# A change to a kernel

A Trainium2 kernel in raw Bass. Each change is traced through the code before it is run; then its result is given, and at the end why.

## The inputs

From the reference program:

~~~python
kernel_name = 'mk_hybrid_d1_jaxref_r4_8a3b77'
~~~

The reference program's inputs, by name, type and shape:

~~~text
L0_attn_a_x: float32 [8, 1024, 256]
L0_attn_a_Wq: float32 [256, 256]
L0_attn_a_Wk: float32 [256, 256]
L0_attn_a_Wv: float32 [256, 256]
L0_attn_a_Wo: float32 [256, 256]
L0_attn_b_maa_x: float32 [256]
L0_attn_b_maa_w: float32 [256]
L0_attn_b_maa_k: float32 [256]
L0_attn_b_maa_v: float32 [256]
L0_attn_b_maa_r: float32 [256]
L0_attn_b_maa_g: float32 [256]
L0_attn_b_maa_w1: float32 [256, 160]
L0_attn_b_maa_w2: float32 [5, 32, 256]
L0_attn_b_Wr: float32 [256, 256]
L0_attn_b_Wk: float32 [256, 256]
L0_attn_b_Wv: float32 [256, 256]
L0_attn_b_Wo: float32 [256, 256]
L0_attn_b_gate_w1: float32 [256, 64]
L0_attn_b_gate_w2: float32 [64, 256]
L0_attn_b_time_decay: float32 [256]
L0_attn_b_decay_w1: float32 [256, 64]
L0_attn_b_decay_w2: float32 [64, 256]
L0_attn_b_u: float32 [4, 64]
L0_attn_b_ln_g: float32 [256]
L0_attn_b_ln_b: float32 [256]
L0_ffn_w_gate: int32 [768, 256]
L0_ffn_w_up: int32 [768, 256]
L0_ffn_w_down: int32 [256, 768]
~~~

## The kernel

This version passes the check below. Parts that the changes do not touch are left out, as marked.

~~~python
import concourse.bass as bass
from concourse import mybir
from contextlib import ExitStack
NB, T, D = 8, 1024, 256
NT = T // 128
HALF = 512
NC = D // 128
NH, DH = 16, 16
HG = 4
NG = NH // HG
HID = 768
NM = HID // 128
DMIX, NMIX = 32, 5
DLOW = 64
WH = 64
NEG = -1.0e38
RING = 6
# ... lines 18 to 23 stand in the diff
    return [(j, f) for j in range(NT) for f in (0, 1) if 128 * j < HALF * (f + 1)]
def max_pieces():
    out = []
    for i in range(NT):
# ... lines 28 to 32 left out
DIAG_UNITS = [len(UNITS) * g + u for g in range(NG) for u, (j, f) in enumerate(UNITS) if 128 * j >= HALF * f]
# ... lines 34 to 48 left out
def psum_plan():
    p = []
    def add(b, kind, ns, who):
        p.extend(((b, kind, i), who) for i in ns)
    def ffn(b, k):
# ... lines 54 to 60 left out
        if k == 1:
            if b + 1 < NB:
                add(b + 1, "ln0", (0, 1), "act")
            add(b, "ln2", (0, 1), "act")
        elif b + 1 < NB:
# ... lines 66 to 72 left out
    for b in range(NB):
        nxt = b + 1 if b + 1 < NB else None
        def ahead(kind, ns, who):
            if nxt is not None:
                add(nxt, kind, ns, who)
        for t in range(NSC + DELAY):
            if t < NSC:
                add(b, "max", (t,), "dve")
            if t in V_AT:
                add(b, "v", (2 + V_AT.index(t),), "act")
# ... lines 83 to 86 left out
        add(b, "o", range(3), "dve")
        add(b, "ln1", (0, 1), "dve")
        add(b, "o", (3,), "dve")
        ffn(b, 1)
# ... lines 91 to 99 stand in the diff
        add(b, "gateh", (0, 1), "act")
        ahead("qk", (2, 3), "dve")
        add(b, "mix", range(12, 16), "dve")
        add(b, "w", range(4), "act")
        add(b, "r", range(4), "act")
        add(b, "mix", range(16, 20), "dve")
# ... lines 106 to 115 left out
        ahead("qk", (4, 5), "dve")
        add(b, "zt", (0, 1), "act")
        add(b, "ob", (0, 1), "dve")
        ahead("qk", (6, 7), "dve")
# ... lines 120 to 126 left out
NTH = {key: n for n, (key, _) in enumerate(PLAN)}
_seen = {"act": 0, "dve": 0}
RANK = []
for _, _who in PLAN:
    _seen[_who] += 1
    RANK.append(_seen[_who])
def build(nc, x_in, w_at, cs, b_vec, b_mat, ffn_w, consts, out):
# ... lines 134 to 137 left out
    with ctx:
        def sb(name, shape, dt=f32):
            return ctx.enter_context(nc.sbuf_tensor(name, shape, dt))
        sems = []
        def sem(name):
            s = ctx.enter_context(nc.semaphore(name))
            sems.append(s)
            return s
        xres = sb("xres", [128, NT, D])
        xT = sb("xT", [128, NC, 1 + T])
        attn = sb("attn", [128, NT, HG, 128])
        xn = attn[:, :, :, :].rearrange("p i g t -> p i (g t)")[:, :, 0:D]
        spare = attn[:, :, :, :].rearrange("p i g t -> p i (g t)")[:, :, D:2 * D]
        rope = sb("rope", [128, 2, T])
        wqkv = sb("wqkv", [128, NC, 3 * D])
        wo = sb("wo", [128, NG, D])
        wgu = sb("wgu", [128, NC, 2 * HID], f32r)
        wd = sb("wd", [128, NM, D], f32r)
        wide_row = sb("wide_row", [128, 128])
# ... lines 157 to 163 stand in the diff
        vec = sb("vec", [128, 8, NC])
        ident = sb("ident", [128, 128])
        identb = sb("identb", [128, 128], bf16)
        causal = sb("causal", [128, 128], bf16)
        sumT = sb("sumT", [128, 2, HALF])
        recip = sb("recip", [128, 2, HALF // 32])
        lmask = sb("lmask", [128, LEVELS, 64], i32)
        dmask = sb("dmask", [128, 128], i32)
        half_neg = sb("half_neg", [128, 8])
        stats = sb("stats", [128, NT, 6])
        mv = sb("mv", [128, NT, 2])
        rstd = sb("rstd", [128, NT])
        mxp = sb("mxp", [128, 2, HG, 12])
        augf = sb("augf", [128, HG * NT])
        aug = sb("aug", [128, 3, HG, NT], bf16)
        augT = sb("augT", [96, 2, 128], bf16)
        stats0 = sb("stats0", [128, NT, 6])
        mv0 = sb("mv0", [128, NT, 2])
        rstd0 = sb("rstd0", [128, NT])
        gst = sb("gst", [128, 8, 6])
        gmv = sb("gmv", [128, 2, 8, 2])
        grs = sb("grs", [128, 2, 8])
        ARENA_AT = -(-nc.sbuf_base // 32) * 32
        ARENA = 125 * 256
        arena = sb("arena", [128, ARENA])
        def region(first, n, dt=f32):
            assert first + n <= ARENA
            a = arena[:, first:first + n]
            return a if dt == f32 else a.bitcast(dt)
        def rounded(name, first, shape):
            assert first + shape[1] * shape[2] <= ARENA
            return nc.alloc_sbuf_tensor_at(name, shape, f32r, offset=ARENA_AT + 4 * first)
        def ct(a):
            return a.rearrange("p (c t) -> p c t", c=NC)
        HIGH = 16384
        LAST = ARENA - 2048
        x0T = ct(region(LAST, 2048))
        qst = region(0, 8192, bf16).rearrange("p (h t) -> p h t", h=NH)
        kst = region(8192, 8192, bf16).rearrange("p (h t) -> p h t", h=NH)
        pt = region(HIGH, 6144).rearrange("p (u h t) -> p u h t", u=3, h=HG)
        vp = region(HIGH + 6144, 4096).rearrange("p (i h d) -> p i h d", i=NT, h=NH)
        rden = region(HIGH + 10240, 1024).rearrange("p (f t) -> p f t", f=2)
        xh = rounded("xh", HIGH, [128, NC, T])
        xl = rounded("xl", HIGH + 2048, [128, NC, T])
        turn = region(HIGH + 4096, 512 * TURNS).rearrange("p (r t) -> p r t", r=TURNS)
        hh = rounded("hh", HIGH + 4096 + 512 * TURNS, [128, SLOTS, HALF])
        hl = rounded("hl", HIGH + 4096 + 512 * (TURNS + SLOTS), [128, SLOTS, HALF])
        assert HIGH + 4096 + 512 * (TURNS + 2 * SLOTS) <= LAST
        xx = ct(region(0, 2048))
# ... lines 213 to 218 stand in the diff
        ku = ct(region(11264, 2048))
        tot = ct(region(13312, 2048))
        turned_half = [region(15360 + 512 * k, 512).rearrange("p (a n) -> p a n", a=2) for k in (0, 1)]
        xf = region(HIGH, 4096).rearrange("p (b c t) -> p b c t", b=2, c=NC)
        A = region(HIGH, 4096).rearrange("p (c n h t) -> p c n h t", c=NC, n=NT, h=2)
        qd = region(HIGH + 4096, 4096).rearrange("p (c h t) -> p c h t", c=NC, h=2)
        gt = region(HIGH + 8192, 2048).rearrange("p (i n) -> p i n", i=NT)
        vt = region(HIGH + 10240, 2048).rearrange("p (i n) -> p i n", i=NT)
        spl = [region(at, 3072, bf16).rearrange("p (k s t) -> p k s t", k=4, s=3) for at in (HIGH + 8192, 12288)]
        S = region(HIGH + 12288, 1024).rearrange("p (c n j) -> p c n j", c=NC, n=NT)
        assert HIGH + 13312 <= LAST
        zT = xT[:, :, 1:1 + T]
        ta = [spare[:, 2 * k:2 * k + 2, :] for k in range(4)]
        parts = nc.dram_tensor("parts", (2, 2, 3, DH, NH // 2, T), bf16).ap()
        ones_dram = nc.dram_tensor("ones_dram", (3, NH, T), bf16).ap()
        PB = [ctx.enter_context(nc.psum_tensor(f"PB{i}", [128, 512], f32)) for i in range(8)]
        s_w = sem("weights_loaded")
        s_cast = sem("weights_cast")
        s_zero = sem("consts_zeroed")
# ... lines 238 to 241 left out
        filled = sem("psum_filled")
# ... lines 243 to 258 left out
        parts_out = [[sem(f"parts_out{m}_{k}") for k in range(4)] for m in (0, 1)]
# ... lines 260 to 267 left out
        attn_normed = sem("attn_normed")
        tanh_done = [sem("tanh_done1"), sem("tanh_done3")]
        x_high = [sem("x_high1"), sem("x_high3")]
        h_high = [sem("h_high1"), sem("h_high3")]
# ... lines 272 to 277 stand in the diff
        a_zeroed = sem("a_zeroed")
        ku_done = sem("ku_done")
        tot_done = sem("tot_done")
        q_updated = sem("q_updated")
# ... lines 282 to 295 left out
        def wait_filled(eng, b, kind, i):
            eng.wait_ge(filled, NTH[b, kind, i] + 1)
        def wait_emptied(eng, b, kind, i):
            n = NTH[b, kind, i]
            eng.wait_ge(emptied[PLAN[n][1]], RANK[n])
# ... lines 301 to 304 left out
        NW = 2 * NC * HID + NM * D
        WF_AT, WR_AT, ONES_AT = 20 * 1024, 10 * 1024, 26 * 1024
        FLAG_AT = WF_AT - 1
        wf = arena[:, WF_AT:WF_AT + NW]
# ... lines 309 to 314 stand in the diff
            def _(sp):
                def load(dst, src):
# ... lines 317 to 323 stand in the diff
                load(rope[:, 1, :], cs[1])
# ... lines 325 to 333 stand in the diff
                load(low2[DLOW:128, 1, :], b_mat[9])
                load(vec[:, :, :], b_vec[0].rearrange("p (k c) -> p k c", c=NC))
                for k in range(2):
                    load(lng[:, k, :], b_vec[1 + k].partition_broadcast(128))
                load(ident[:, :], consts[0][:, 0:128])
                load(arena[:, 8192:8320], consts[0][:, 128:256])
                load(lmask[:, :, :], consts[1][:, 0:448].rearrange("p (l t) -> p l t", l=LEVELS))
                load(dmask[:, :], consts[1][:, 448:576])
                ai = arena[:, :].bitcast(i32)
# ... lines 343 to 349 stand in the diff
                sp.dma_start(wgu[:, :, HID:2 * HID].bitcast(f32), up).then_inc(s_raw, 16)
                sp.dma_start(wd[:, :, :].bitcast(f32), down).then_inc(s_raw, 16)
                sp.wait_ge(s_split, 5)
# ... lines 353 to 374 stand in the diff
                dve.wait_ge(s_split, 2)
                dve.tensor_tensor(arena[:, 0:NW], wf, wr[:, 0, :].bitcast(f32), ALU.subtract).then_inc(s_split, 1)
                dve.wait_ge(s_split, 3)
                dve.tensor_scalar(arena[:, 0:NW], arena[:, 0:NW], 0.0, None, ALU.not_equal).then_inc(s_split, 1)
                dve.wait_ge(s_split, 4)
                dve.reduce_max(arena[:, FLAG_AT:FLAG_AT + 1], arena[:, 0:NW], axis=AX.X).then_inc(s_split, 1)
                dve.wait_ge(s_flag, 16)
                dve.reduce_max(arena[0:1, WR_AT - 1:WR_AT], wide_row[0:1, :], axis=AX.X).then_inc(s_split, 1)
                dve.wait_ge(s_split, 6)
                dve.tensor_copy(wide_flag[0:1, :], arena[0:1, WR_AT - 1:WR_AT])
                dve.tensor_copy(causal[:, :], arena[:, 8192:8320])
                dve.tensor_copy(identb[:, :], ident[:, :]).then_inc(s_cast, 1)
        def stack_loads(sp, p, m):
            heads = slice(8 * m, 8 * m + 8)
            for k in range(4):
                sp.wait_ge(parts_out[m][k], 48 * (p + 1))
            for run, (first, n) in enumerate(RUNS):
                for blk in range(first, first + n):
                    sp.dma_start(qst[DH * blk:DH * blk + DH, heads, :],
                                 parts[m, 0, run, :, :, :]).then_inc(stacked[m], 16)
            for first, n in RUNS:
                sp.dma_start(kst[DH * first:DH * (first + n), heads, :],
                             parts[m, 1, 0:n, :, :, :].rearrange("s d h t -> (s d) h t")).then_inc(stacked[m], 16)
            if m:
                sp.dma_start(kst[AUG:AUG + 3, :, :], ones_dram).then_inc(ones_loaded, 16)
# ... lines 400 to 403 left out
        with nc.Block() as block:
            @block.sync
            def _(sp):
                def rows(a, b, f):
                    return a[b, HALF * f:HALF * f + HALF, :].rearrange("(i p) c -> p i c", p=128)
                def x0_in(p):
                    for f in (0, 1):
                        sp.dma_start(x0[:, 4 * f:4 * f + 4, :], rows(x_in, p, f)).then_inc(x0_loaded[f], 16)
                def x_in_again(b):
                    for f in (0, 1):
                        if b:
                            sp.wait_ge(stored[f], 16 * b)
                        sp.dma_start(xres[:, 4 * f:4 * f + 4, :], rows(x_in, b, f)).then_inc(x_loaded[f], 16)
                def parts_store(p, es):
                    for e in es:
                        m, f, q = unit(e)
                        sp.wait_ge(lo_done, 8 * p + e + 1)
                        for s in range(3):
                            sp.dma_start(parts[m, q, s, :, :, HALF * f:HALF * f + HALF].rearrange("d h t -> h d t"),
# ... lines 423 to 425 left out
                stack_loads(sp, 0, 0)
                parts_store(0, range(4, 8))
                stack_loads(sp, 0, 1)
                for b in range(NB):
                    x_in_again(b)
                    for g in range(NG):
                        wait_emptied(sp, b, "aug", g)
                        for r in range(3):
                            sp.dma_start(qst[AUG + r:AUG + r + 1, HG * g:HG * g + HG, :],
                                         augT[32 * r:32 * r + 32, g % 2, :]).then_inc(aug_loaded[g], 16)
# ... lines 436 to 441 stand in the diff
                        stack_loads(sp, b + 1, 0)
                        parts_store(b + 1, range(4, 8))
                        stack_loads(sp, b + 1, 1)
                    for f in (0, 1):
                        sp.wait_ge(resid[3], 4 * b + 2 * f + 2)
                        sp.dma_start(rows(out, b, f), xres[:, 4 * f:4 * f + 4, :]).then_inc(stored[f], 16)
                for f in (0, 1):
                    sp.wait_ge(stored[f], 16 * NB)
            @block.gpsimd
            def _(pool):
# ... lines 452 to 460 left out
                for b in range(NB):
                    ahead = b + 1 < NB
# ... lines 463 to 489 left out
                    def h_low_part(k, s, e):
                        pool.wait_ge(h_high[s], 2 * NM * b + e + 1)
                        pool.tensor_tensor(hl[:, e % SLOTS, :], turn[:, e % TURNS, :], hh[:, e % SLOTS, :].bitcast(f32),
                                           ALU.subtract).then_inc(h_low[s], 1)
                    for e in range(2 * NM):
                        h_low_part(1, 0, e)
                        if e == 1 and ahead:
                            ln_scale(0, b + 1, 0)
                        if e == 9:
                            ln_scale(2, b, 0)
                    ln_scale(2, b, 1)
                    pool.memset(qd[0:64, :, 1, :], 0.0).then_inc(qd_zeroed, 1)
# ... lines 502 to 513 stand in the diff
                    for l in range(LEVELS):
                        if l:
                            pool.wait_ge(tot_done, LEVELS * b + l)
                        dst = tot[:, :, at_:at_ + n]
                        s2 = src.rearrange("p c (n a) -> p c n a", a=2)
# ... lines 519 to 533 left out
                    for n in range(4):
# ... lines 535 to 546 left out
                        pool.tensor_tensor(z, z, lng[:, 1:2, :].broadcast_to([128, 2, D]), ALU.add).then_inc(gn_chain, 1)
# ... lines 548 to 554 left out
            def _(act):
                def x0T_copy(p, f):
                    for n in (2 * f, 2 * f + 1):
                        wait_filled(act, p, "ln0", n)
                        act.activation(x0T[:, n % 2, HALF * f:HALF * f + HALF], bank(p, "ln0", n)[:, :],
                                       ACT.Copy).then_inc(act_emptied, 1)
                def high(p, e):
                    act.wait_ge(roped, 8 * p + e + 1)
                    act.activation(halves(spl[e // 4][:, e % 4, 0, :]), ta[e % 4], ACT.Copy).then_inc(hi_done, 1)
                def mid(p, e):
                    act.wait_ge(rem_done, 8 * p + e + 1)
                    act.activation(halves(spl[e // 4][:, e % 4, 1, :]), ta[e % 4], ACT.Copy).then_inc(mid_done, 1)
# ... lines 567 to 575 left out
                for b in range(NB):
                    ahead = b + 1 < NB
# ... lines 578 to 582 left out
                    for n in range(4):
                        wait_filled(act, b, "v", n)
                        act.activation(vp[:, 2 * n:2 * n + 2, :, 0:DH],
                                       bank(b, "v", n)[:, :].rearrange("p (i h d) -> p i h d", i=2, h=NH),
                                       ACT.Copy).then_inc(act_emptied, 1)
                    def pv_out(g):
                        act.wait_ge(pv_units, (NG * b + g + 1) * len(UNITS))
                        for f in (0, 1):
                            act.activation(attn[:, 4 * f:4 * f + 4, g, :],
                                           PB[6 + f][:, :].rearrange("p (i t) -> p i t", i=4),
                                           ACT.Copy).then_inc(pv_copied, 1)
# ... lines 594 to 605 left out
                    def xT_copy(ns):
                        for n in ns:
                            f, c = n // 2, n % 2
                            wait_filled(act, b, "ln2", n)
                            act.activation(xT[:, c, 1 + HALF * f:1 + HALF * f + HALF], bank(b, "ln2", n)[:, :],
                                           ACT.Copy).then_inc(act_emptied, 1)
                    def ffn(k, s):
                        def x_parts(ns):
                            for n in ns:
                                f, c = n // 2, n % 2
                                wait_filled(act, b, f"ln{k}", n)
                                act.activation(xh[:, c, HALF * f:HALF * f + HALF], bank(b, f"ln{k}", n)[:, :],
                                               ACT.Copy).then_inc(x_high[s], 1)
                        def h_part(e):
# ... lines 620 to 622 left out
                            act.activation(hh[:, e % SLOTS, :], turn[:, e % TURNS, :], ACT.Copy).then_inc(h_high[s], 1)
# ... lines 624 to 636 left out
                    if ahead:
                        x0T_copy(b + 1, 0)
                    xT_copy((0, 1))
                    def lora_out(ns):
                        for n in ns:
                            l, f = n % 2, n // 2
# ... lines 643 to 648 stand in the diff
                        high(b + 1, 0)
                        high(b + 1, 1)
                    lora_out((2, 3))
                    if ahead:
# ... lines 653 to 659 left out
                    hidden_out("dech", 64)
                    if ahead:
                        x0T_copy(b + 1, 1)
                    hidden_out("gateh", 0)
                    if ahead:
                        high(b + 1, 2)
                        high(b + 1, 3)
                    for n in range(4):
                        c, f = n % 2, n // 2
                        w = wdec[:, c, HALF * f:HALF * f + HALF]
                        wait_filled(act, b, "w", n)
                        act.activation(w, bank(b, "w", n)[:, :], ACT.Exp, bias=vec[:, 6, c:c + 1]).then_inc(decay_exp, 1)
                        act.wait_ge(decay_exp, 4 * b + n + 1)
                        act.activation(w, w, ACT.Exp, scale=-1.0).then_inc(act_emptied, 1)
                    act.wait_ge(qd_zeroed, 2 * b + 2)
                    for n in range(4):
                        c, f = n % 2, n // 2
                        wait_filled(act, b, "r", n)
                        act.activation(qd[0:64, c, 0, HALF * f:HALF * f + HALF], bank(b, "r", n)[0:64, :], ACT.Copy)
                        act.activation(qd[64:128, c, 1, HALF * f:HALF * f + HALF], bank(b, "r", n)[64:128, :],
                                       ACT.Copy).then_inc(act_emptied, 1)
                    if ahead:
                        mid(b + 1, 2)
                        mid(b + 1, 3)
                    for n in range(4):
                        c, f = n % 2, n // 2
                        wait_filled(act, b, "k", n)
                        act.activation(kk[:, c, HALF * f:HALF * f + HALF], bank(b, "k", n)[:, :],
                                       ACT.Copy).then_inc(act_emptied, 1)
                    if ahead:
                        for k in range(4):
                            act.wait_ge(parts_out[0][k], 48 * (b + 2))
                    for n in range(4):
                        wait_filled(act, b, "vb", n)
                        act.activation(vt[:, 2 * n:2 * n + 2, :], bank(b, "vb", n)[:, :].rearrange("p (i n) -> p i n", i=2),
                                       ACT.Copy).then_inc(act_emptied, 1)
                    for n in range(4):
                        wait_filled(act, b, "g", n)
                        act.activation(gt[:, 2 * n:2 * n + 2, :], bank(b, "g", n)[:, :].rearrange("p (i n) -> p i n", i=2),
                                       ACT.Copy).then_inc(act_emptied, 1)
                    for n in range(4):
                        wait_filled(act, b, "kt", n)
                        act.activation(kn[:, n // 2, 4 * (n % 2):4 * (n % 2) + 4, :],
                                       bank(b, "kt", n)[:, :].rearrange("p (n i) -> p n i", n=4),
                                       ACT.Copy).then_inc(act_emptied, 1)
                    for n in range(4):
                        f, c = n // 2, n % 2
                        wait_filled(act, b, "zt", n)
                        act.activation(zT[:, c, HALF * f:HALF * f + HALF], bank(b, "zt", n)[:, :],
                                       ACT.Copy).then_inc(act_emptied, 1)
                        if ahead and n % 2:
# ... lines 711 to 716 left out
            def _(dve):
# ... lines 718 to 723 left out
                def ln_norm(k, b, f, src, dst, v_, r_):
                    dve.wait_ge(ln_aggr[k], 8 * b + 4 * f + 4)
                    dve.wait_ge(ln_rstd[k], 2 * b + f + 1)
                    for i in range(4 * f, 4 * f + 4):
                        dve.tensor_scalar(dst[:, i, :], src[:, i, :], v_[:, i, 0:1], r_[:, i:i + 1],
                                          ALU.subtract, ALU.mult).then_inc(ln_out[k], 1)
# ... lines 730 to 736 left out
                def rotary(p, e):
                    f = e // 2 % 2
                    ps = halves(bank(p, "qk", e)[:, :])
                    cos, sin = (halves(rope[:, r, HALF * f:HALF * f + HALF]) for r in (0, 1))
                    main, turned = ta[e % 4], turned_half[e % 2]
                    if e >= 4:
                        dve.wait_ge(lo_done, 8 * p + e - 3)
                    if e >= 2:
                        dve.wait_ge(roped, 8 * p + e - 1)
                    wait_filled(dve, p, "qk", e)
                    dve.stream_shuffle(turned, ps, ROTATE).then_inc(rot_chain, 1)
                    dve.tensor_tensor(main, ps, cos, ALU.mult).then_inc(dve_emptied, 1)
                    dve.wait_ge(rot_chain, 16 * p + 2 * e + 1)
                    dve.tensor_tensor(turned, turned, sin, ALU.mult).then_inc(rot_chain, 1)
                    wait_emptied(dve, p, "qk", e)
                    dve.wait_ge(rot_chain, 16 * p + 2 * e + 2)
                    dve.tensor_tensor(main, main, turned, ALU.add).then_inc(roped, 1)
                def remainder(p, e):
                    dve.wait_ge(hi_done, 8 * p + e + 1)
                    dve.tensor_tensor(ta[e % 4], ta[e % 4], halves(spl[e // 4][:, e % 4, 0, :]),
                                      ALU.subtract).then_inc(rem_done, 1)
                def low(p, e):
                    dve.wait_ge(mid_done, 8 * p + e + 1)
                    dve.tensor_tensor(halves(spl[e // 4][:, e % 4, 2, :]), ta[e % 4], halves(spl[e // 4][:, e % 4, 1, :]),
                                      ALU.subtract).then_inc(lo_done, 1)
                def pair(what, p, e):
                    what(p, e)
                    what(p, e + 1)
# ... lines 765 to 767 left out
                for e in (0, 2, 4, 6):
                    pair(rotary, 0, e)
                    pair(remainder, 0, e)
                    pair(low, 0, e)
                for b in range(NB):
                    ahead = b + 1 < NB
# ... lines 774 to 821 left out
                    for g in range(NG):
# ... lines 823 to 835 left out
                        dve.scalar_tensor_tensor(out=af, in0=mg[:, :, 0:8], scalar=-1.0, in1=aug[:, 0, :, :],
                                                 op0=ALU.mult, op1=ALU.subtract).then_inc(aug_chain, 1)
# ... lines 838 to 840 left out
                        dve.tensor_tensor(af, af, aug[:, 1, :, :], ALU.subtract).then_inc(aug_chain, 1)
# ... lines 842 to 847 left out
                    def x_low(k, s, ns):
                        for n in ns:
                            f, c = n // 2, n % 2
                            cols = slice(HALF * f, HALF * f + HALF)
                            dve.wait_ge(x_high[s], 4 * b + n + 1)
                            dve.tensor_tensor(xl[:, c, cols], bank(b, f"ln{k}", n)[:, :], xh[:, c, cols].bitcast(f32),
                                              ALU.subtract).then_inc(dve_emptied, 1)
# ... lines 855 to 873 left out
                    def ffn(k, s):
                        for e in range(2 * NM):
                            if e == 2:
                                x_low(k, s, (2, 3))
                                if k == 1 and ahead:
# ... lines 879 to 885 left out
                            if e == 4 and k == 1 and ahead:
# ... lines 887 to 889 left out
                    def differences(n):
                        f, c = n // 2, n % 2
                        cols = slice(HALF * f, HALF * f + HALF)
                        now = xT[:, c, 1 + HALF * f:1 + HALF * f + HALF]
                        wait_emptied(dve, b, "ln2", n)
                        dve.tensor_tensor(xx[:, c, cols], xT[:, c, cols], now, ALU.subtract).then_inc(xx_done, 1)
                        dve.wait_ge(xx_done, 4 * b + n + 1)
                        dve.scalar_tensor_tensor(out=xxx[:, c, cols], in0=xx[:, c, cols], scalar=vec[:, 0, c:c + 1],
                                                 in1=now, op0=ALU.mult, op1=ALU.add).then_inc(xxx_done, 1)
                    def mixed(n):
                        mi, f, c = n // 4, n // 2 % 2, n % 2
                        cols = slice(HALF * f, HALF * f + HALF)
                        if mi == 2:
                            wait_filled(dve, b, "dech", 1)
                        if mi == 3:
                            wait_filled(dve, b, "gateh", 1)
                        if mi == 4:
                            wait_filled(dve, b, "r", 3)
                        wait_filled(dve, b, "mix", n)
                        fi = MIX_ORDER[mi]
                        dve.scalar_tensor_tensor(out=xf[:, mi % 2, c, cols], in0=bank(b, "mix", n)[:, :],
                                                 scalar=vec[:, 1 + fi, c:c + 1], in1=xx[:, c, cols],
                                                 op0=ALU.add, op1=ALU.mult).then_inc(dve_emptied, 1)
                    differences(0)
                    differences(1)
                    down(1, 2)
# ... lines 916 to 927 stand in the diff
                                x0_means(b + 1, 1)
                            if n == 3:
                                pair(low, b + 1, 0)
                            if n == 7:
                                x0_norm(b + 1, 1)
                            if n == 11:
                                pair(rotary, b + 1, 2)
                            if n == 15:
                                pair(remainder, b + 1, 2)
                    if ahead:
                        pair(low, b + 1, 2)
# ... lines 939 to 949 left out
                    for l in range(LEVELS):
                        m = 1 << l
                        tm = wdec if l == 0 else tot[:, :, 1024 - 1024 // (m // 2):1024 - 1024 // m]
                        for c in range(NC):
# ... lines 954 to 964 left out
                            for h in (0, 1):
                                p = slice(64 * h, 64 * h + 64)
# ... lines 967 to 985 left out
                    for n in range(4):
# ... lines 987 to 997 left out
                        dve.tensor_tensor(z.rearrange("p i (h j) -> p i h j", j=WH),
                                          bank(b, "y", n)[:, :].rearrange("p (i h j) -> p i h j", i=2, j=WH),
                                          gmv[:, n % 2, :, 0:1].rearrange("p (i h) a -> p i h a", i=2).broadcast_to([128, 2, 4, WH]),
                                          ALU.subtract).then_inc(dve_emptied, 1)
                        wait_emptied(dve, b, "y", n)
                        dve.tensor_tensor(z, z, lng[:, 0:1, :].broadcast_to([128, 2, D]), ALU.mult).then_inc(gn_lng, 1)
                    if ahead:
                        pair(rotary, b + 1, 4)
                    for n in range(4):
                        if n == 2 and ahead:
                            pair(rotary, b + 1, 6)
                        if n == 3:
                            if ahead:
                                pair(remainder, b + 1, 6)
                            x_low(3, 1, (0, 1))
                        residual("ob", n, 2)
                        if n == 0 and ahead:
                            pair(remainder, b + 1, 4)
                        if n == 1 and ahead:
                            pair(low, b + 1, 4)
                        if n % 2:
                            ln_half(3, n // 2)
                    if ahead:
                        pair(low, b + 1, 6)
# ... lines 1022 to 1025 left out
            def _(pe):
# ... lines 1027 to 1029 left out
                def transposes(b, kind, src, need, each, ns):
                    for n in ns:
# ... lines 1032 to 1038 left out
                        last.then_inc(filled, 1)
                def transpose_x0(p, f):
                    transposes(p, "ln0", spare, ln_out[0], 1, (2 * f, 2 * f + 1))
                def qk_item(p, e):
# ... lines 1043 to 1045 left out
                    w0 = D * q + 128 * m
# ... lines 1047 to 1049 left out
                    last.then_inc(filled, 1)
                def v_item(p, n):
                    wait_bank(pe, p, "v", n)
                    for a in (0, 1):
                        i = 2 * n + a
                        for c in range(NC):
                            last = mm(bank(p, "v", n)[:, D * a:D * a + D], x0T[:, c, 128 * i:128 * i + 128],
                                      wqkv[:, c, 2 * D:3 * D], start=(c == 0), stop=(c == NC - 1))
                    last.then_inc(filled, 1)
# ... lines 1059 to 1066 left out
                for b in range(NB):
                    ahead = b + 1 < NB
                    def transpose_x(k, ns):
                        transposes(b, f"ln{k}", xn, ln_out[k], 1, ns)
                    def max_item(g, k):
# ... lines 1072 to 1080 left out
                        last.then_inc(filled, 1)
                    def score_item(g, k):
# ... lines 1083 to 1088 left out
                        mm(ps[:, 0:n], kst[0:AUG + 3, h, 128 * j:128 * j + 128], qst[0:AUG + 3, h, t0:t0 + n],
                           start=True, stop=True).then_inc(filled, 1)
                    def pv(g, u):
# ... lines 1092 to 1096 left out
                        if t0 == 128 * j:
                            pe.wait_ge(masked, len(DIAG_UNITS) * b + DIAG_UNITS.index(U) + 1)
# ... lines 1099 to 1104 left out
                    for t in range(NSC + DELAY):
# ... lines 1106 to 1109 left out
                        if t in V_AT:
                            v_item(b, 2 + V_AT.index(t))
                        if NPC <= t < NSC + NPC and t % NPC == AUG_AT:
# ... lines 1113 to 1115 left out
                            pe.transpose(bank(b, "aug", g)[0:96, 0:64].bitcast(bf16),
                                         aug[:, :, :, :].rearrange("p r h i -> p (r h i)"), identb[:, :]).then_inc(filled, 1)
# ... lines 1118 to 1130 left out
                    def out_proj(n, a, gs):
                        for g in gs:
                            last = mm(bank(b, "o", n)[:, D * a:D * a + D], attn[:, 2 * n + a, g, :], wo[:, g, :],
# ... lines 1134 to 1139 left out
                    for n in range(4):
                        pe.wait_ge(attn_normed, 8 * b + 2 * NG - 1 + n // 2)
                        out_proj(n, 0, (NG - 1,))
                        out_proj(n, 1, range(NG)).then_inc(filled, 1)
                        if n == 2:
                            transpose_x(1, (0, 1))
                    def ffn(k, s, general):
                        def gate_up(e, r):
                            f, m = e // NM, e % NM
                            rows = slice(HID * r + 128 * m, HID * r + 128 * m + 128)
                            cols = slice(HALF * f, HALF * f + HALF)
                            wait_bank(pe, b, f"gu{k}", 2 * e + r)
                            for c in range(NC):
                                for x in (xh, xl):
                                    w, v = wgu[:, c, rows], x[:, c, cols]
# ... lines 1155 to 1158 left out
                            last.then_inc(filled, 1)
                        def down(n, a, ms):
# ... lines 1161 to 1164 left out
                            t = slice(128 * (2 * n + a) - HALF * f, 128 * (2 * n + a) - HALF * f + 128)
                            for m in ms:
                                for h in (hh, hl):
# ... lines 1168 to 1170 left out
                                    last = mm(bank(b, f"dn{k}", n)[:, D * a:D * a + D], v, w,
                                              start=(m == 0 and h is hh), stop=(m == NM - 1 and h is hl))
                            return last
                        for e in range(2 * NM):
# ... lines 1175 to 1178 left out
                            if e == NM + DOWN_AT // 2:
                                for n in (0, 1):
                                    down(n, 0, range(NM))
                                    down(n, 1, range(NM)).then_inc(filled, 1)
# ... lines 1183 to 1186 left out
                        if k == 1:
                            if ahead:
                                transpose_x0(b + 1, 0)
                            transpose_x(2, (0, 1))
                        elif ahead:
                            v_item(b + 1, 0)
                            v_item(b + 1, 1)
                        for n in (2, 3):
                            down(n, 0, (NM - 1,))
                            down(n, 1, range(NM)).then_inc(filled, 1)
                    with pe.If_ne(wide, 0):
                        ffn(1, 0, True)
                    with pe.Else():
                        ffn(1, 0, False)
                    def mix_item(n):
# ... lines 1202 to 1211 stand in the diff
                    def lora_item(n):
                        l, f = n % 2, n // 2
                        pe.wait_ge(xxx_done, 4 * b + 2 * f + 2)
                        wait_bank(pe, b, "lora", n)
                        for c in range(NC):
                            last = mm(bank(b, "lora", n)[:, :], mw1[:, c, 32 * l:32 * l + 128],
                                      xxx[:, c, HALF * f:HALF * f + HALF], start=(c == 0), stop=(c == NC - 1))
# ... lines 1219 to 1225 stand in the diff
                                          xf[:, slot, c, HALF * f:HALF * f + HALF], start=(c == 0), stop=(c == NC - 1))
                            last.then_inc(filled, 1)
                    def channel_major(kind, w0, slot, n0):
                        for n in range(4):
                            co, f = n % 2, n // 2
                            pe.wait_ge(mix_added, 20 * b + 4 * n0 + 2 * f + 2)
# ... lines 1232 to 1235 left out
                            last.then_inc(filled, 1)
                    def qk_ahead(es):
                        if ahead:
                            for e in es:
                                qk_item(b + 1, e)
                    lora_item(0)
# ... lines 1242 to 1251 stand in the diff
                    mix_items(8, 4)
                    hidden("gateh", 0, 0, 1, 1)
                    qk_ahead((2, 3))
                    mix_items(12, 4)
                    for n in range(4):
# ... lines 1257 to 1259 left out
                        mm(bank(b, "w", n)[:, :], low2[:, 1, 128 * co:128 * co + 128],
                           th[:, HALF * f:HALF * f + HALF], start=True, stop=True).then_inc(filled, 1)
                    channel_major("r", 0, 0, 2)
                    mix_items(16, 4)
                    channel_major("k", D, 1, 3)
                    for n in range(4):
                        pe.wait_ge(mix_added, 20 * b + 16 + 2 * (n // 2) + 2)
                        wait_bank(pe, b, "vb", n)
                        for a in (0, 1):
                            i = 2 * n + a
                            for c in range(NC):
                                last = mm(bank(b, "vb", n)[:, D * a:D * a + D], xf[:, 0, c, 128 * i:128 * i + 128],
                                          bm[:, c, 2 * D:3 * D], start=(c == 0), stop=(c == NC - 1))
                        last.then_inc(filled, 1)
                    def gate_item(n):
                        wait_bank(pe, b, "g", n)
                        for a in (0, 1):
                            last = mm(bank(b, "g", n)[:, D * a:D * a + D], th[:, 128 * (2 * n + a):128 * (2 * n + a) + 128],
                                      low2[:, 0, :], start=True, stop=True)
                        last.then_inc(filled, 1)
                    wait_emptied(pe, b, "r", 3)
                    for n in range(8):
# ... lines 1282 to 1289 left out
                        last.then_inc(filled, 1)
                    for l in range(LEVELS):
                        m = 1 << l
                        for c in range(NC):
                            for q in (0, 1):
# ... lines 1295 to 1304 left out
                                last.then_inc(filled, 1)
                        if l < 4:
                            gate_item(l)
                    for n in range(4):
# ... lines 1309 to 1315 left out
                        last.then_inc(filled, 1)
                    for n in KV_ORDER:
# ... lines 1318 to 1326 left out
                        last.then_inc(filled, 1)
                    wait_emptied(pe, b, "level", LEVELS * 4 - 1)
                    pe.wait_ge(q_updated, 4 * LEVELS * (b + 1))
                    for n in range(4):
                        wait_bank(pe, b, "y", n)
                        pe.wait_ge(s_chain, 14 * b + 2 * (2 * n + 1))
                        for a in (0, 1):
                            ch = 2 * n + a
                            for hd in range(4):
                                c, h = hd // 2, hd % 2
                                o = bank(b, "y", n)[:, D * a + WH * hd:D * a + WH * hd + WH]
# ... lines 1338 to 1340 left out
                        last.then_inc(filled, 1)
                    for f in (0, 1):
                        qk_ahead((4 + 2 * f, 5 + 2 * f))
                        pe.wait_ge(gn_chain, 12 * b + 6 * f + 6)
                        for c in range(NC):
# ... lines 1346 to 1350 left out
                            last.then_inc(filled, 1)
                        wait_emptied(pe, b, "zt", 2 * f + 1)
                        for n in (2 * f, 2 * f + 1):
                            wait_bank(pe, b, "ob", n)
                            for a in (0, 1):
                                i = 2 * n + a
                                for c in range(NC):
                                    last = mm(bank(b, "ob", n)[:, D * a:D * a + D], zT[:, c, 128 * i:128 * i + 128],
                                              bm[:, c, 3 * D:4 * D], start=(c == 0), stop=(c == NC - 1))
                            last.then_inc(filled, 1)
# ... lines 1361 to 1366 left out
def kernel(**inputs):
# ... lines 1368 to 1373 left out
    for name, w in (("wq", wq), ("wk", wk), ("wv", g["L0_attn_a_Wv"]), ("wo", g["L0_attn_a_Wo"])):
        arrays[name] = w.T
# ... lines 1376 to 1380 left out
    for name in ("w_gate", "w_up", "w_down"):
        arrays["f_" + name] = g["L0_ffn_" + name].T
    inv = (np.float32(1.0) / np.float32(10000.0) ** (np.arange(0, DH, 2, dtype=np.float32) / np.float32(DH))).astype(np.float32)
    ang = (np.arange(T, dtype=np.float32)[:, None] * inv[None, :]).astype(np.float32)
    cos = np.concatenate([np.cos(ang)] * 2, 1).T
    sin = np.concatenate([-np.sin(ang), np.sin(ang)], 1).T
# ... lines 1387 to 1399 left out
    out = nc.dram_tensor("out", (NB, T, D), mybir.dt.float32, kind="ExternalOutput").ap()
# ... lines 1401 to 1405 left out
~~~

## The check

Each version is built for the chip and then run in the instruction-level simulator with its race detector on. The run must end, and the outputs must be finite and agree with the reference within bounds. A version can fail by a data race, a semaphore race, a deadlock, NaN or inf, wrong values, a read of memory that it has not written, or a refusal by the build. The simulator fills memory that was never written with NaN and refuses most reads of bytes that still belong to an earlier tile. The race detector takes semaphore waits and drains, with what follows from them, as order. Queue order serves between TensorE's matmuls and transposes, except in the row-tile case below; on another engine it does not order a compute instruction's write after an earlier compute instruction's read, whatever the distance. It also counts as data races, when nothing orders them, two engines on one PSUM bank and 32-partition quadrant, reads included; two matmuls from different row tiles of one tiling mode into one bank and quadrant; and two Pool instructions in which different Q7 cores both read or both write the same 16 partitions, the cores being counted from each operand's start partition. A wait on an engine's compute instruction covers its earlier compute instructions. Most reads of SBUF or PSUM bytes last written under another tensor's name are refused, padding included.

## Change 1, to the kernel above

~~~diff
--- before.py
+++ after.py
@@ -18,6 +18,7 @@
 RUNS = [(0, 3), (3, 2), (5, 1)]
 AUG = DH * 6
 MIX_ORDER = [0, 4, 3, 1, 2]
+MIX_AT = [0, 1, 4, 5, 2, 3, 6, 7] + list(range(8, 4 * NMIX))
 LEVELS = 7
 ROTATE = [16 * (i // 16) + (i + 8) % 16 for i in range(32)]
 def score_units():
@@ -91,9 +92,8 @@
         add(b, "lora", (0, 1), "act")
         ahead("qk", (0, 1), "dve")
         add(b, "ln2", (2, 3), "act")
-        add(b, "mix", (0, 1), "dve")
         add(b, "lora", (2, 3), "act")
-        add(b, "mix", range(2, 8), "dve")
+        add(b, "mix", MIX_AT[:8], "dve")
         add(b, "dech", (0, 1), "act")
         ahead("ln0", (2, 3), "act")
         add(b, "mix", range(8, 12), "dve")
@@ -157,7 +157,7 @@
         wide_flag = sb("wide_flag", [128, 1], i32)
         bm = sb("bm", [128, NC, 4 * D])
         mw1 = sb("mw1", [128, NC, NMIX * DMIX])
-        mw2 = sb("mw2", [128, NMIX, D])
+        mw2 = sb("mw2", [96, NMIX, D], f32r)
         low1 = sb("low1", [128, NC, 2 * DLOW])
         low2 = sb("low2", [128, 2, D])
         lng = sb("lng", [128, 2, D])
@@ -213,6 +213,9 @@
         xxx, kn = ct(region(2048, 2048)), region(2048, 2048).rearrange("p (c n i) -> p c n i", c=NC, n=NT)
         lora = ct(region(4096, 2048))
         th = region(6144, 1024)
+        lora_hi = rounded("lora_hi", 7168, [128, NC, T])
+        lora_lo = rounded("lora_lo", HIGH + 11264, [128, NC, T])
+        mix_in = [rounded(f"mix_in{fi}", at, [96, 1, T]) for fi, at in enumerate((11264, 12288, 13312, 14336, 4096))]
         wdec = ct(region(7168, 2048))
         kk = ct(region(9216, 2048))
         x0 = region(9216, 2048).rearrange("p (i n) -> p i n", i=NT)
@@ -272,6 +275,9 @@
         h_low = [sem("h_low1"), sem("h_low3")]
         xx_done = sem("xx_done")
         xxx_done = sem("xxx_done")
+        lora_high = sem("lora_high")
+        lora_low = sem("lora_low")
+        mix_ready = [[sem(f"mix_ready{f}_{mi}") for mi in range(NMIX)] for f in (0, 1)]
         mix_added = sem("mix_added")
         decay_exp = sem("decay_exp")
         qd_zeroed = sem("qd_zeroed")
@@ -309,6 +315,7 @@
         gate, up = (wf[:, NC * HID * r:NC * HID * (r + 1)].rearrange("p (c n) -> p c n", c=NC) for r in (0, 1))
         down = wf[:, 2 * NC * HID:].rearrange("p (m n) -> p m n", m=NM)
         wr = rounded("wr", WR_AT, [128, 1, NW])
+        w2 = arena[0:96, 5120:5120 + NMIX * D].rearrange("p (f n) -> p f n", f=NMIX)
         ones = arena[96:99, ONES_AT:ONES_AT + 512].bitcast(bf16).rearrange("p (a n) -> p a n", a=1).broadcast_to([3, NH, T])
         with nc.Block() as block:
             @block.sync
@@ -317,7 +324,7 @@
                     sp.dma_start(dst, src).then_inc(s_w, 16)
                 for k, w in enumerate(w_at[0:3]):
                     load(wqkv[:, :, D * k:D * k + D], w.rearrange("(c p) n -> p c n", p=128))
-                sp.wait_ge(s_zero, 7)
+                sp.wait_ge(s_zero, 6)
                 for h in range(NH):
                     load(wo[32 * (h % HG):32 * (h % HG) + DH, h // HG, :], w_at[3][DH * h:DH * h + DH, :])
                 load(rope[:, 0, :], cs[0])
@@ -325,9 +332,8 @@
                 for k in range(4):
                     load(bm[:, :, D * k:D * k + D], b_mat[k].rearrange("(c p) n -> p c n", p=128))
                 load(mw1[:, :, :], b_mat[4].rearrange("(c p) n -> p c n", p=128))
-                for f in range(NMIX):
-                    r = 32 * f if f < 4 else 96
-                    load(mw2[r:r + 32, f, :], b_mat[5][f, :, :])
+                for r in (0, 32, 64):
+                    load(w2[r:r + 32, :, :], b_mat[5].rearrange("f r n -> r f n"))
                 load(low1[:, :, 0:DLOW], b_mat[6].rearrange("(c p) n -> p c n", p=128))
                 load(low1[:, :, DLOW:2 * DLOW], b_mat[8].rearrange("(c p) n -> p c n", p=128))
                 load(low2[0:DLOW, 0, :], b_mat[7])
@@ -343,7 +349,7 @@
                 load(ai[:, 0:1536].rearrange("p (c n) -> p c n", c=NC), ffn_w[0].rearrange("(c p) n -> p c n", p=128))
                 load(ai[:, 1536:3072].rearrange("p (c n) -> p c n", c=NC), ffn_w[1].rearrange("(c p) n -> p c n", p=128))
                 load(ai[:, 3072:4608].rearrange("p (m n) -> p m n", m=NM), ffn_w[2].rearrange("(m p) n -> p m n", p=128))
-                sp.wait_ge(s_zero, 8)
+                sp.wait_ge(s_zero, 7)
                 sp.dma_start(ones_dram, ones).then_inc(s_ones, 16)
                 sp.wait_ge(s_split, 1)
                 sp.dma_start(wgu[:, :, 0:HID].bitcast(f32), gate).then_inc(s_raw, 16)
@@ -353,22 +359,24 @@
                 sp.dma_start(wide_row[0:1, :], arena[:, FLAG_AT:FLAG_AT + 1]).then_inc(s_flag, 16)
                 sp.wait_ge(s_raw, 48)
                 sp.wait_ge(s_ones, 16)
-            NLOAD = 3 + NH + 2 + 4 + 1 + NMIX + 4 + 1 + 2 + 4 + 3
+            NLOAD = 3 + NH + 2 + 4 + 1 + 3 + 4 + 1 + 2 + 4 + 3
             @block.gpsimd
             def _(pool):
                 pool.memset(wo[:, :, :], 0.0).then_inc(s_zero, 1)
-                pool.memset(mw2[:, :, :], 0.0).then_inc(s_zero, 1)
                 pool.memset(low2[:, :, :], 0.0).then_inc(s_zero, 1)
                 pool.memset(half_neg[:, :], -0.5).then_inc(s_zero, 1)
                 pool.memset(xT[:, :, 0:1], 0.0).then_inc(s_zero, 1)
                 pool.memset(arena[:, 10000:10001], 0.0).then_inc(s_zero, 1)
                 pool.memset(augf[:, :], 0.0).then_inc(s_zero, 1)
-                pool.wait_ge(s_zero, 7)
+                pool.wait_ge(s_zero, 6)
                 pool.memset(arena[96:99, ONES_AT:ONES_AT + 512].bitcast(bf16), 1.0).then_inc(s_zero, 1)
             @block.vector
             def _(dve):
                 dve.wait_ge(s_w, 16 * NLOAD)
                 ai = arena[:, :].bitcast(i32)
+                dve.tensor_copy(mw2[:, :, :], w2).then_inc(s_cast, 1)
+                dve.wait_ge(s_cast, 1)
+                dve.tensor_tensor(mw2[64:96, :, :], w2[64:96, :, :], mw2[64:96, :, :].bitcast(f32), ALU.subtract)
                 dve.tensor_copy(wf, ai[:, 0:NW]).then_inc(s_split, 1)
                 dve.wait_ge(s_split, 1)
                 dve.tensor_copy(wr[:, 0, :], wf).then_inc(s_split, 1)
@@ -436,6 +444,15 @@
                     if b + 1 < NB:
                         wait_filled(sp, b, "o", 0)
                         x0_in(b + 1)
+                    for f in (0, 1):
+                        cols = slice(HALF * f, HALF * f + HALF)
+                        sp.wait_ge(lora_low, 4 * b + 2 * f + 2)
+                        for mi, fi in enumerate(MIX_ORDER):
+                            l, r = (0, 32 * fi) if fi < 4 else (1, 96)
+                            for k, part in enumerate((lora_hi, lora_lo, lora_hi)):
+                                sp.dma_start(mix_in[fi][32 * k:32 * k + 32, 0, cols].bitcast(f32),
+                                             part[r:r + 32, l, cols].bitcast(f32)).then_inc(mix_ready[f][mi], 16)
+                    if b + 1 < NB:
                         parts_store(b + 1, range(4))
                         wait_filled(sp, b, "kv", KV_ORDER[-1])
                         sp.wait_ge(s_chain, 14 * (b + 1))
@@ -502,12 +519,12 @@
                     pool.wait_ge(qd_zeroed, 2 * b + 1)
                     pool.memset(qd[64:128, :, 0, :], 0.0).then_inc(qd_zeroed, 1)
                     pool.wait_ge(qd_zeroed, 2 * b + 2)
-                    for n in range(4 * NMIX):
+                    for j, n in enumerate(MIX_AT):
                         c, f = n % 2, n // 2 % 2
                         wait_emptied(pool, b, "mix", n)
                         a = xf[:, n // 4 % 2, c, HALF * f:HALF * f + HALF]
                         pool.tensor_tensor(a, a, xT[:, c, 1 + HALF * f:1 + HALF * f + HALF], ALU.add).then_inc(mix_added, 1)
-                        if ahead and n == 3:
+                        if ahead and j == 3:
                             ln_scale(0, b + 1, 1)
                     wait_emptied(pool, b, "w", 3)
                     src, at_, n = wdec, 0, 512
@@ -643,6 +660,12 @@
                             wait_filled(act, b, "lora", n)
                             act.activation(lora[:, l, HALF * f:HALF * f + HALF], bank(b, "lora", n)[:, :],
                                            ACT.Tanh).then_inc(act_emptied, 1)
+                        for n in ns:
+                            l, f = n % 2, n // 2
+                            p = slice(96 * l, 128)
+                            wait_emptied(act, b, "lora", n)
+                            act.activation(lora_hi[p, l, HALF * f:HALF * f + HALF], lora[p, l, HALF * f:HALF * f + HALF],
+                                           ACT.Copy).then_inc(lora_high, 1)
                     lora_out((0, 1))
                     xT_copy((2, 3))
                     if ahead:
@@ -916,12 +939,24 @@
                     down(1, 3)
                     ln_means(2, b, 1, stats, mv)
                     ln_norm(2, b, 1, xres, xn, mv, rstd)
+                    def lora_low_part(n):
+                        l, f = n % 2, n // 2
+                        p, cols = slice(96 * l, 128), slice(HALF * f, HALF * f + HALF)
+                        dve.wait_ge(lora_high, 4 * b + n + 1)
+                        dve.tensor_tensor(lora_lo[p, l, cols], lora[p, l, cols], lora_hi[p, l, cols].bitcast(f32),
+                                          ALU.subtract).then_inc(lora_low, 1)
+                    lora_low_part(0)
+                    lora_low_part(1)
                     if ahead:
-                        pair(rotary, b + 1, 0)
+                        rotary(b + 1, 0)
                     differences(2)
                     differences(3)
-                    for n in range(4 * NMIX):
-                        mixed(n)
+                    if ahead:
+                        rotary(b + 1, 1)
+                    lora_low_part(2)
+                    lora_low_part(3)
+                    for n, k in enumerate(MIX_AT):
+                        mixed(k)
                         if ahead:
                             if n == 1:
                                 pair(remainder, b + 1, 0)
@@ -1202,10 +1237,10 @@
                         mi, q = n // 4, n % 4
                         f, co = q // 2, q % 2
                         fi = MIX_ORDER[mi]
-                        wait_emptied(pe, b, "lora", 2 * f + 1)
+                        pe.wait_ge(mix_ready[f][mi], 48 * (b + 1))
                         wait_bank(pe, b, "mix", n)
                         mm(bank(b, "mix", n)[:, :], mw2[:, fi, 128 * co:128 * co + 128],
-                           lora[:, fi // 4, HALF * f:HALF * f + HALF], start=True, stop=True).then_inc(filled, 1)
+                           mix_in[fi][:, 0, HALF * f:HALF * f + HALF], start=True, stop=True).then_inc(filled, 1)
                     def mix_items(first, n):
                         for q in range(first, first + n):
                             mix_item(q)
@@ -1219,7 +1254,7 @@
                         last.then_inc(filled, 1)
                     def hidden(kind, r, w0, slot, n0):
                         for f in (0, 1):
-                            pe.wait_ge(mix_added, 20 * b + 4 * n0 + 2 * f + 2)
+                            pe.wait_ge(mix_added, 20 * b + MIX_AT.index(4 * n0 + 2 * f + 1) + 1)
                             wait_bank(pe, b, kind, f)
                             for c in range(NC):
                                 last = mm(bank(b, kind, f)[r:r + 64, :], low1[:, c, w0:w0 + DLOW],
@@ -1242,10 +1277,10 @@
                     lora_item(1)
                     qk_ahead((0, 1))
                     transpose_x(2, (2, 3))
-                    mix_items(0, 2)
                     lora_item(2)
                     lora_item(3)
-                    mix_items(2, 6)
+                    for n in MIX_AT[:8]:
+                        mix_item(n)
                     hidden("dech", 64, DLOW, 0, 0)
                     if ahead:
                         transpose_x0(b + 1, 1)
~~~

### Trace

1. Hunks in order.
- `MIX_AT = [0,1,4,5,2,3,6,7,8..19]`: a new order for the mix items.
- `psum_plan`: both `lora` pairs now precede the first eight mix items.
- `mw2` becomes `[96, NMIX, D]` in f32r.
- `lora_hi`, `lora_lo` and five `mix_in` tensors are laid over the arena; semaphores `lora_high`, `lora_low`, `mix_ready[2][5]` are added.
- Setup: `w2` staging in the arena, `s_zero` counts 7→6 and 8→7, three loads instead of five, a DVE split of `mw2`.
- SP: 30 copies per batch from `lora_hi`/`lora_lo` to `mix_in`.
- Pool and DVE follow `MIX_AT`; ACT writes `lora_hi`; DVE writes `lora_lo` and separates rotary 0 and 1.
- PE: `mix_item` waits on `mix_ready` and reads `mix_in`; `hidden` uses `MIX_AT.index`; issue order follows the plan.

2. Setup counts. Pool increments `s_zero` for wo, low2, half_neg, xT, the arena word and augf, which is 6; the ones memset makes 7. Both SP waits match. `NLOAD` replaces NMIX by 3, and the loop over `(0, 32, 64)` makes three loads. `w2` covers arena 5120..6400. NW = 2·2·768 + 6·256 = 4608, so the raw weights (0..4608), the causal staging (8192..8320), `wr` (10240..14848) and `wf` (20480..25088) miss it. Closed.

3. Split of `mw2`. `tensor_copy(mw2, w2)` rounds all 96 rows; `dve.wait_ge(s_cast, 1)` orders the in-place subtract on 64..96. Both SBUF inputs of the subtract start at partition 64, so they share a quadrant. Rows become hi, hi, lo of the weight; `mix_in` rows are hi, lo, hi of lora. The sum is hi·hi + hi·lo + lo·hi, the intended compensated product. K = 96 on both operands, N = 512 in one bank. Values and operands close.

4. Arena overlaps by word.
- `lora_hi` 7168..9216 is exactly `wdec`.
- `lora_lo` 27648..29696 covers the upper half of `vt` and all of `S`; `spl[0]` ends at 27648.
- `mix_in[0..3]` fill 11264..15360, over `ku`, `tot` and `spl[1]`.
- `mix_in[4]` 4096..5120 is `lora[:, 0]`.
Each needs its last old reader before the first new writer, and the reverse.

5. Does the copy into `mix_in[4]` overwrite lora while it is still read? For f = 0 SP waits `lora_low >= 4b+2`, met after DVE parts 0 and 1, which themselves waited for `lora_high`. Columns 0..511 of `lora[:,0]` then have no reader left. For f = 1 the wait is 4b+4, after parts 2 and 3. Closed.

6. Is `hl` from FFN 1 possibly still read when DVE writes `lora_lo`? `lora_low_part` stands after `down(1, 3)` on DVE and waits for ACT's lora output, which follows PE's `lora_item`, after all the FFN 1 matmuls. Closed.

7. Does `tot` overwrite `mix_in[2]` early? Pool goes through all twenty `wait_emptied(pool, b, "mix", n)` before the level loop, and each mix item was matmulled before it was emptied. The same covers `mix_in[3]`. `vt`: PE's `vb` waits `mix_added` 20b+18 and is issued after mix items 16..19, which waited for their `mix_ready`. So ACT's `vt` write over `lora_lo` follows every `lora_lo` copy. Closed.

8. Does ACT's `wdec` write follow every `lora_hi` copy? The writer is `act.activation(w, bank(b, "w", n)[:, :], ACT.Exp, ...)`, after `wait_filled(act, b, "w", n)`. The readers are SP's copies `part[r:r + 32, l, cols]`, of which k = 0 and k = 2 read `lora_hi`. With `MIX_ORDER = [0,4,3,1,2]`, mi = 4 means fi = 2, so l = 0, r = 64: `lora_hi[64:96, 0, cols]`.
PE's order is `mix_items(12, 4)`, the four `w` matmuls, `channel_major("r", ...)`, then `mix_items(16, 4)`. Items 12..15 wait on `mix_ready[f][3]`. The first wait on `mix_ready[f][4]` is in item 16 for f = 0 and item 18 for f = 1, both after `w` is filled.
Take b = 0, n = 2: c = 0, f = 1. ACT writes `wdec[:, 0, 512:1024]`, words 7680..8191 on all partitions. SP's last copies, f = 1 and mi = 4, read these words on partitions 64..95. These are the last copies SP issues in this group, so no wait on an earlier copy can cover them.

9. Does another path order that pair? `mix_ready` is waited only in `mix_item`. ACT before `w` waits on `high(b+1, 2)` and `high(b+1, 3)`, whose `roped` comes from DVE's rotary after loop index 11. DVE's mixed(16) comes later and itself waits for `r` 3. Lines 653 to 659 (ACT) and 1257 to 1259 (PE) are left out, but they are unchanged and cannot name the new semaphore; PE reaches its wait on it only later in its own order. `wait_bank` for `w` concerns earlier plan entries, and the plan puts `mix` 16..19 after `w` and `r`. SP's issue order gives nothing: the Trainium skill's DMA page says that only a DMA's own full semaphore count tells that it has finished. The pair is unordered. For f = 0, mi = 4 the same hole exists against n = 0.

10. Remaining places: deadlock. PE issues qk 0,1, ln2 2,3, lora 2,3, then mix; the plan agrees. ACT waits in `high(b+1, 1)` for rotary 1, which DVE runs after `differences(3)`, which needs only ACT's earlier `xT_copy((2, 3))`. DVE's `lora_low_part(2)` follows rotary 1, so ACT can reach `lora_out((2, 3))`. SP then passes 4b+4 and reaches `parts_store`, ahead of ACT's wait on `parts_out`. No cycle.

11. Counts. `MIX_AT.index(1)+1 = 2` and `index(3)+1 = 6` serve dech; `index(5)+1 = 4` and `index(7)+1 = 8` serve gateh. Three copies at 16 make 48 per batch for each `mix_ready`. One engine increments each of `lora_high` and `lora_low`. No semaphore race shows.

12. Weighing. Build legality, values, counts and progress close. The fi = 2 copies out of `lora_hi` against ACT's first Exp into `wdec` have no semaphore path between them in any batch, beginning with b = 0. In time the copies may well finish first, so the numbers could be right, but the race detector goes by order. The forecast is a data race.

Verdict before the run: it fails with a data race (chance of passing: 6 in 100).

### Result

The version failed with a data race.

~~~text
RaceCondition: Single-core race (core 0)
WRITE(arena) without proper synchronization with prior op READ(lora_hi_53) that updates mix_ready1_4 to 48, but this WRITE only waited on mix_ready1_4 >= 0. The prior op is SDMA packets on HWDGE queue of SP (qSPDynamicHW) engines 0,1,2,3,4,5,6,7,8,9,10,11,12,13,14,15 (#138 on engine 0).
Prior Instruction I-279 :  SP DMACopy out=[dt.float32@mix_in2_57_set+66048:[[1024, 32], [1, 512]]] in=[dt.float32@lora_hi_53_set+131584:[[2048, 32], [1, 512]]] queue=qSPDynamicHW mode=Copy oob_is_err=True cce_op=AluOpType.bypass single_packet=False ant_dge_precooked=False  update:S[mix_ready1_4]+=16
Current Instruction I-4297 : ACT Activation wait:S[psum_filled]>=479 out=[dt.float32@arena_set+7680:[[32000, 128], [1, 512]]] in=[dt.float32@PB4_set:[[512, 128], [1, 512]], dt.float32@vec_set+12:[[16, 128], [1, 1]], 1, 0] func=ActivationFunctionType.Exp  update:S[decay_exp]++1
~~~

## Why change 1 failed

Another version passed the same check. Against the failing version:

~~~diff
--- before.py
+++ after.py
@@ -687,6 +687,8 @@
                     if ahead:
                         high(b + 1, 2)
                         high(b + 1, 3)
+                    for f in (0, 1):
+                        act.wait_ge(mix_ready[f][NMIX - 1], 48 * (b + 1))
                     for n in range(4):
                         c, f = n % 2, n // 2
                         w = wdec[:, c, HALF * f:HALF * f + HALF]
~~~

The message matches the third copy of b = 0 with f = 1, mi = 4. Its source offset is 131584 = 64·2048 + 512, i.e. `lora_hi[64:96, 0, 512:1024]`. Its target is 66048 = 64·1024 + 512, i.e. rows 64..96 of `mix_in[2]`; `MIX_ORDER[4]` is 2.

`lora_hi` is laid at 7168, the address of `wdec`. ACT's first Exp for n = 2 writes arena 7680..8191 on all 128 partitions, which includes those bytes. Before it ACT waits `psum_filled`; PE issues the `w` matmuls after mix items 12..15, whose last `mix_ready` waits are for mi = 3. PE waits on `mix_ready[1][4]` only in items 18 and 19, after `w`. Hence "only waited on mix_ready1_4 >= 0". In the kernel before the change this `wdec` write stands too, but no DMA source shared its space.

The repair makes ACT wait for 48·(b+1) on `mix_ready[f][NMIX - 1]` before the Exp. That is the full count of three copies, so it cures the race.

The deciding rule is the Trainium skill's DMA page: landing is known from the completion semaphore. On a chip a late copy would carry decay values into the mix; how often was not run.

The trace in hindsight. Step 8 decided it and named the reported pair exactly.

Step 9 is false in "For f = 0, mi = 4 the same hole exists against n = 0", and in its ground that "only a DMA's own full semaphore count" tells. The DMA page says an engine's semaphore increment lands after every earlier write from that engine. PE waits `mix_ready[1][3]` before `w`; those copies are issued after f = 0, mi = 4 and have the same shape, 32 by 512, so they use the same 16 engines. Their full count covers the earlier ones. The report agrees: it names n = 2, though ACT writes n = 0 first. Step 12 repeats the slip in "The fi = 2 copies": only those of f = 1 lack a path.

Step 9 also leaned on left-out lines, harmlessly, since they are unchanged. The passing run settles steps 10 and 11 for the simulator.

To carry over. When a new DMA source is laid over a buffer that another engine later rewrites, find for the last copy issued, and for each earlier copy that is on another queue or does not use the same engines, a completion wait that the writer inherits; a consumer's wait placed after the rewrite does not protect it.
